# A change to a kernel

A Trainium2 kernel in raw Bass. Each change is traced through the code before it is run; then its result is given, and at the end why.

## The inputs

From the reference program:

~~~python
kernel_name = 'mk_xattn_ffn_d4_seqx_r4_2afb4a'
~~~

The reference program's inputs, by name, type and shape:

~~~text
x: float32 [16, 112, 256]
ctx_1024: float32 [16, 375, 256]
mask_1x1xSxS2_ik0: int32 [1, 1, 112, 375]
mask_SxS2_bk0: bool [112, 375]
L0_xattn_W_q: float32 [256, 256]
L0_xattn_b_q: float32 [256]
L0_xattn_W_k: float32 [256, 256]
L0_xattn_b_k: float32 [256]
L0_xattn_W_v: float32 [256, 256]
L0_xattn_b_v: float32 [256]
L0_xattn_W_o: float32 [256, 256]
L0_xattn_b_o: float32 [256]
L0_ffn_router_DE: float32 [256, 8]
L0_ffn_w1_eDF: float32 [8, 256, 704]
L0_ffn_w3_eDF: float32 [8, 256, 704]
L0_ffn_w2_eFD: float32 [8, 704, 256]
L0_ffn_ws1_DF: float32 [256, 704]
L0_ffn_ws3_DF: float32 [256, 704]
L0_ffn_ws2_FD: float32 [704, 256]
L1_xattn_Wq: float32 [256, 256]
L1_xattn_bq: float32 [256]
L1_xattn_Wk: float32 [256, 256]
L1_xattn_bk: float32 [256]
L1_xattn_Wv: float32 [256, 256]
L1_xattn_bv: float32 [256]
L1_ffn_gate_w: float32 [8, 256]
L1_ffn_W1: float32 [8, 384, 256]
L1_ffn_W2: float32 [8, 256, 192]
L1_ffn_Ws1: float32 [768, 256]
L1_ffn_Ws2: float32 [256, 384]
L2_xattn_Wq: float32 [1024, 256]
L2_xattn_Wk: float32 [1024, 256]
L2_xattn_Wv: float32 [1024, 256]
L2_xattn_Wo: float32 [256, 1024]
L2_xattn_bo: float32 [256]
L2_ffn_Wr: float32 [256, 8]
L2_ffn_br: float32 [8]
L2_ffn_W1: float32 [8, 256, 512]
L2_ffn_b1: float32 [8, 512]
L2_ffn_W2: float32 [8, 512, 256]
L2_ffn_b2: float32 [8, 256]
L3_xattn_Wq: float32 [256, 256]
L3_xattn_Wk: float32 [256, 256]
L3_xattn_Wv: float32 [256, 256]
L3_xattn_Wo: float32 [256, 256]
L3_ffn_router_w: float32 [8, 256]
L3_ffn_router_b: float32 [8]
L3_ffn_w1: float32 [8, 256, 1024]
L3_ffn_b1: float32 [8, 1024]
L3_ffn_w2: float32 [8, 1024, 256]
L3_ffn_b2: float32 [8, 256]
L3_ffn_gamma: float32 [256]
L3_ffn_beta: float32 [256]
~~~

## The kernel

This version passes the check below. Parts that the changes do not touch are left out, as marked.

~~~python
from contextlib import ExitStack
import concourse.bass as bass
import numpy as np
from concourse import mybir
F32 = mybir.dt.float32
F32R = mybir.dt.float32r
I32 = mybir.dt.int32
U8 = mybir.dt.uint8
U32 = mybir.dt.uint32
ALU = mybir.AluOpType
ACT = mybir.ActivationFunctionType
AX_X = mybir.AxisListType.X
P = 128
B = 16
S = 112
SK = 375
# ... lines 17 to 19 left out
D = 256
ND = D // P
E = 8
CHUNK = 4
NCH = B // CHUNK
TOK = CHUNK * S
# ... lines 26 to 33 left out
FFN = {
    0: dict(F=704, shared=1, K=1, gated=True),
    1: dict(F=192, shared=2, K=2, gated=True),
    2: dict(F=512, shared=0, K=2, gated=False),
    3: dict(F=1024, shared=1, K=0, gated=False),
# ... lines 39 to 60 left out
PLACE = {
    0: dict(up=WF_AT + SLOT1 - 22528, out=[TAB_AT], shared=WF_AT + SLOT1, hot=10240,
            back=[WF_AT + SLOT1 - 22528]),
    1: dict(up=WF_AT, out=[V_AT], shared=WF_AT + 6144, hot=10240, back=[10240, V_AT]),
    2: dict(up=10240, out=[18432, W2A_AT + 3 * 2048], b1=W2A_AT + 2048, b2=W2A_AT + 5 * 2048, hot=WF_AT + SLOT1 - 392,
# ... lines 66 to 71 left out
class Att:
    def __init__(self, L, sems, before):
        a = ATT[L]
        self.L, self.H, self.dh = L, a["H"], a["dh"]
# ... lines 76 to 82 left out
        self.masked = a["fill"] is not None
# ... lines 84 to 87 left out
        self.banks = [5, 6, 7] if self.stack else [6, 7]
        self.GB = len(self.banks)
        self.QG = min(4, self.NO)
        self.NV, self.NS = (8, 8) if self.H == 1 else (2, 2)
        self.moe = L < 3
        self.G = B * self.H
        self.plan = self.numbered(self.steps())
# ... lines 95 to 152 left out
    @staticmethod
    def numbered(steps):
        out = []
        n = 0
        for s in steps:
# ... lines 158 to 162 left out
    def steps(self):
# ... lines 164 to 264 left out
class Ffn:
    def __init__(self, L, sem):
        f = FFN[L]
        self.L, self.F = L, f["F"]
        self.NS, self.K = f["shared"], f["K"]
        self.tiles = ftiles(f["F"])
        self.NF = len(self.tiles)
        self.at_b1 = ND * self.F
        self.at_out = self.at_b1 + self.NF
        self.at_b2 = self.at_out + self.NF * D
# ... lines 275 to 278 left out
        self.mid = n("shared_mid_ready")
        self.out = n("shared_out_ready")
        self.used = n("shared_mid_used")
MOE_SEMS = dict(
    x_stored="tokens_stored", xT_ps="block_xT_psum", xT_sb="block_xT_sbuf", bhid="block_hidden_ready",
    bact="block_act_done", bmid="block_mid_ready", mT_ps="block_midT_psum", mT_sb="block_midT_sbuf",
    bout="block_out_steps", yb="block_out_sbuf", gathered="results_added", shid="moe_shared_hidden_ready",
    sact="moe_shared_act_done", smid="moe_shared_mid_ready", sout="moe_shared_out_steps",
    sadded="moe_shared_out_added")
class Moe:
    def __init__(self, L, sem, sems, before):
        f = FFN[L]
        self.L, self.F, self.gated, self.K, self.NS = L, f["F"], f["gated"], f["K"], f["shared"]
        self.NB = BLOCKS[L]
# ... lines 293 to 296 left out
        self.M = self.NB * self.G
# ... lines 298 to 303 left out
        self.at = PLACE[L]
        self.tiles = ftiles(self.F)
        self.NF = len(self.tiles)
        self.steps = [(q, c, t) for q in range(self.NS) for c in range(B // 2) for t in range(self.NF)]
        self.size = ND * 2 * self.F + self.NF * D
# ... lines 309 to 317 left out
        self.r_slots = n("router_slots")
        self.w_up = n("input_weights_landed")
        self.w_out = [n(f"output_weights_landed{k}") for k in range(2 if self.streamed else 1)]
        if not self.gated:
            self.w_b = n("biases_landed")
        if self.padded:
            self.pad = n("mid_pads_cleared")
        if self.NS:
            self.w_shared = n("shared_weights_landed")
            self.early_out = n("early_sums_out")
        (self.x_stored, self.xT_ps, self.xT_sb, self.bhid, self.bact, self.bmid, self.mT_ps, self.mT_sb, self.bout,
         self.yb, self.gathered, self.shid, self.sact, self.smid, self.sout, self.sadded) = (sems[k] for k in MOE_SEMS)
        self.bx, self.ys, self.back = sems["bx"], sems["ys"], sems["back"]
        totals = dict(x_stored=16 * B // 4, xT_ps=self.NB, xT_sb=self.NB, bhid=self.M, bact=self.M * self.gated,
                      bmid=self.M, mT_ps=self.M, mT_sb=self.M, bout=self.M, yb=self.NB, gathered=self.K * B,
                      shid=len(self.steps), sact=len(self.steps), smid=len(self.steps), sout=len(self.steps),
                      sadded=self.NS * B // 2)
        p = before
        self.end = {k: (p.end[k] if p else 0) + v for k, v in totals.items()}
        first = {k: (p.end[k] if p else 0) for k in totals}
        (self.x_stored0, self.xT_ps0, self.xT_sb0, self.bhid0, self.bact0, self.bmid0, self.mT_ps0, self.mT_sb0,
         self.bout0, self.yb0, self.gathered0, self.shid0, self.sact0, self.smid0, self.sout0, self.sadded0) =             (first[k] for k in MOE_SEMS)
        landings = lambda slots: [16 * len(range(k, self.NB, slots)) if k < slots else 0 for k in range(2 * NSLOT)]
        self.bx0 = p.bx_end if p else [0] * (2 * NSLOT)
        self.ys0 = p.ys_end if p else [0] * (2 * NSLOT)
        self.bx_end = [a + b for a, b in zip(self.bx0, landings(self.NX))]
# ... lines 344 to 356 stand in the diff
    def __init__(self, sem):
        self.dve = sem("ln_dve")
        self.act = sem("ln_std")
        self.xn = sem("ln_xn")
        self.ps = sem("ln_psum")
        self.xT = sem("ln_xT")
    def at(self, k):
        return (k + 1) // 2 * (2 * B + 2) + k // 2 * (B // 2 * (LN_STEPS + 2))
def build(nc, A):
    ctx = ExitStack()
    with ctx:
        sb = lambda name, shape, dt=F32: ctx.enter_context(nc.sbuf_tensor(name, shape, dt))
        sem = lambda name: ctx.enter_context(nc.semaphore(name))
        bank = [ctx.enter_context(nc.psum_tensor(f"bank{k}", [P, 512], F32)) for k in range(8)]
        x = sb("x", [S, B * D])
        xnT = sb("xnT", [P, ND, B * S])
        ident = sb("ident", [P, P])
        sel16 = sb("sel16", [P, 8])
        stats = sb("stats", [S, B, 6])
        mv = sb("mv", [S, B, 2])
        std = sb("std", [S, B])
        rstd = sb("rstd", [S, B])
        nmr = sb("nmr", [S, B])
        xn = sb("xn", [S, 2, 2, D])
        def within(at, name, shape, dt=F32):
            with nc.sbuf_tensor(f"below_{name}", [P, at], F32), nc.sbuf_tensor(name, shape, dt) as t:
# ... lines 383 to 391 left out
        def part(at, n, rows=P):
# ... lines 393 to 401 left out
        on = sb("on", [S, 1024])
        oT = sb("oT", [P, max(8 * S, 2 * 512)])
        mx = sb("mx", [S, 3])
        sums = sb("sums", [S, 2, 16])
# ... lines 406 to 418 left out
        STACK_DMAS = [2 * NSTACK * 16, NSTACK * 16]
# ... lines 420 to 423 left out
        hg = oT[:, 0:2 * 512].rearrange("p (b n) -> p b n", b=2)
        mid = sb("mid", [P, 2, TOK])
# ... lines 426 to 451 left out
        maski = mid[0:S, 1, 0:SK].bitcast(I32)
        lanei = mid[0:S, 0, 0:P].bitcast(I32)
        idi = mid[0:S, 0, P:P + 2 * B].bitcast(I32)
        sparei = mid[:, 0, 160:160 + max(BLOCKS)].bitcast(I32)
        rampi = mid[0:S, 0, 200:200 + max(BLOCKS)].bitcast(I32)
# ... lines 457 to 460 left out
        loaded = {k: sem(f"loaded_{k}") for k in ["x", "w0", "w1", "w2", "w3", "mask", "bias0", "bias1", "bo2",
# ... lines 462 to 468 left out
        for L in (0, 3):
# ... lines 470 to 480 left out
        for L in range(4):
# ... lines 482 to 488 left out
        for L in range(3):
# ... lines 490 to 524 left out
        def w_shared(f, q=0):
            at = f.at["shared"] + q * f.size
            n = ND * f.F
            up = [part(at + u * n, n).rearrange("p (k f) -> p k f", k=ND) for u in range(2)]
            return up, part(at + 2 * n, f.NF * D).rearrange("p (t n) -> p t n", n=D)
# ... lines 530 to 532 left out
        acc = [nc.dram_tensor(f"results{f.L}", (1 + 2 * B * S + f.NB * P, D), F32).ap() for f in ffn[:3]]
# ... lines 534 to 537 left out
        def ln_stats(dve, k, of):
# ... lines 539 to 547 left out
            dve.scalar_tensor_tensor(out=nmr[:, :], in0=mv[:, :, 0], scalar=-1.0, in1=rstd[:, :],
                                     op0=ALU.mult, op1=ALU.mult).then_inc(ln.dve, 1)
# ... lines 550 to 553 left out
        def ln_vector(dve, k):
            ln_stats(dve, k, xb)
            for pair in range(B // 2):
                if pair >= 2 and k != 2:
                    dve.wait_ge(ln.ps, k // 2 * (B // 2) + pair - 1)
                for bb in range(2):
                    b = 2 * pair + bb
                    ins = dve.tensor_scalar(xnl(k, b), xb(b), rstd[:, b:b + 1], nmr[:, b:b + 1],
                                            ALU.mult, ALU.add)
                ins.then_inc(ln.xn, 1)
        def ln_scalar(act, k):
            ln_std(act, k)
            for pair in range(B // 2):
                act.wait_ge(ln.ps, k // 2 * (B // 2) + pair + 1)
                act.activation(xnT[:, :, pair * 2 * S:(pair + 1) * 2 * S],
                               bank[pair % 2][:, 0:ND * 2 * S].rearrange("p (k t) -> p k t", k=ND),
                               ACT.Copy).then_inc(ln.xT, 1)
# ... lines 571 to 590 left out
        def fold_scalar(act):
            act.wait_ge(folded_ps, 1)
            act.activation(w_att(1, 2), bank[0][:, 0:ND * D].rearrange("p (d n) -> p d n", d=ND), ACT.Copy)
            act.activation(key_shift, bank[3][0:S, 0:D], ACT.Copy, scale=ATT[1]["scale"])
            act.activation(folded[:, 0:ND], bank[3][:, D:D + ND], ACT.Copy, scale=-ATT[1]["scale"])
            act.activation(folded[0:S, ND:ND + 1], bank[3][0:S, D + ND:D + ND + 1], ACT.Copy, scale=ATT[1]["scale"])\
                .then_inc(folded_sb, 1)
        def shift_rows(pool):
            pool.wait_ge(folded_sb, 1)
            done = 0
            for c in range(NCH):
# ... lines 602 to 605 left out
                pool.tensor_tensor(products, rows1[:, four, :], key_shift.unsqueeze(1).broadcast_to([S, CHUNK, D]),
                                   ALU.mult).then_inc(shifted, 1)
# ... lines 608 to 662 left out
        def freed_all(eng, t, kind, b):
            for k in range(t.GB):
                former = [s[5] for s in t.gens if s[1] == kind and s[2] == b and s[5] % t.GB == k]
                if former:
                    freed(eng, t, max(former))
# ... lines 668 to 670 left out
        def att_tensor(pe, t):
# ... lines 672 to 674 left out
            def gen(kind, b, o, h, n):
                dst = bank[t.banks[n % t.GB]]
# ... lines 677 to 816 left out
        def row_sum(t, b):
            return sums[:, b % 2, :] if t.H == 16 else sums[:, 0, b % t.NS:b % t.NS + 1]
        def att_vector(dve, t):
            L, H, dh, per = t.L, t.H, t.dh, t.per
            n_chain = t.ch0
            if t.masked:
                dve.wait_ge(loaded["mask"], 32)
                m = maski if L == 0 else maskb
                dve.tensor_scalar(maskf[:, :], m[:, :], 0.0, t.a["fill"], ALU.is_equal, ALU.mult)\
# ... lines 826 to 838 left out
                dve.tensor_tensor(fac[:, :], flag[:, 0:1], flag[:, 1:2], ALU.mult).then_inc(t.chain, 1)
# ... lines 840 to 864 left out
            if t.halves:
                dve.wait_ge(loaded["w2"], 64)
                for n in range(2):
                    halve(wH[:, n, 0, :], wH[:, n, 1, :], w2A[:, 1 + n, :], n * 2)
            def split(b, part):
# ... lines 870 to 875 left out
                if part and b:
                    former, n = (t.stacked8, STACK_DMAS[1]) if part == 2 else (t.stacked, STACK_DMAS[0])
                    dve.wait_ge(former[(b - 1) % 2], n * ((b - 1) // 2 + 1))
# ... lines 879 to 881 left out
            def gen(kind, b, o, h, n):
                src = bank[t.banks[n % t.GB]]
                if kind == "i":
# ... lines 885 to 888 left out
                    ins = dve.tensor_tensor(both, sums_of, both, ALU.mult)
# ... lines 890 to 895 left out
                if kind == "q" and t.stack:
# ... lines 897 to 899 left out
                    for j in range(t.NO):
                        out = queries[:, 0, j, :].rearrange("p (e s) -> p e s", e=2)
                        q2 = src[:, j * S:(j + 1) * S].unsqueeze(1).broadcast_to([P, 2, S])
                        if t.a["bq"]:
                            ins = dve.scalar_tensor_tensor(out=out, in0=q2, scalar=biasA[:, 0, j:j + 1],
                                                           in1=by_parity, op0=ALU.add, op1=ALU.mult)
                        else:
                            ins = dve.tensor_tensor(out, q2, by_parity, ALU.mult)
                elif kind == "q":
                    ins = dve.tensor_scalar(qmv(t, b)[:, o:o + t.QG, :],
                                            src[:, 0:t.QG * S].rearrange("p (o t) -> p o t", t=S),
                                            qscale, None, ALU.mult)
                elif kind == "v" and t.stack:
                    if b == 0 and o == 0:
                        dve.wait_ge(padded, 1)
                    ins = dve.tensor_tensor(pad_of(b, o), src[0:KT, 0:D].rearrange("p (j e d) -> p j e d", e=2, d=16),
                                            bvB[0:KT, :].rearrange("p (j e d) -> p j e d", e=2, d=16), ALU.add)
                elif kind == "o" and H == 1:
                    dve.wait_ge(bv_added, b // 2 + 1)
                    dve.wait_ge(t.chain, t.ch0 + b + 1)
                    ins = dve.scalar_tensor_tensor(out=xb(b), in0=src[0:S, 0:D], scalar=rinv[:, 0, b % 16:b % 16 + 1],
                                                   in1=xb(b), op0=ALU.mult, op1=ALU.add)
                elif kind == "o":
                    ins = dve.tensor_tensor(xb(b), src[0:S, 0:D], xb(b), ALU.add)
                else:
                    logits = src[0:S, 0:2 * E].rearrange("p (b e) -> p b e", e=E)
# ... lines 926 to 936 left out
            def row_norm(pair, i):
# ... lines 938 to 948 left out
                elif i == 3:
                    dve.wait_ge(rooted, L * (B // 2) + pair + 1)
                    ins = dve.scalar_tensor_tensor(out=nmr[:, two], in0=mv[:, two, 0], scalar=-1.0, in1=y,
                                                   op0=ALU.mult, op1=ALU.mult)
                else:
# ... lines 954 to 957 left out
                    for b in (2 * pair, 2 * pair + 1):
                        ins = dve.tensor_scalar(xnr(t, b), xb(b), rstd[:, b:b + 1], nmr[:, b:b + 1], ALU.mult, ALU.add)
# ... lines 960 to 962 left out
            def norm(b):
                c0 = n_chain + b * t.NC
                p = b % 2
                if H > 1:
                    dve.wait_ge(t.probs, t.h0 + (b + 1) * H)
                    dve.reciprocal(rinv[:, p, :], row_sum(t, b)).then_inc(t.chain, 1)
                    if t.stack:
                        dve.wait_ge(t.chain, c0 + 1)
                        dve.tensor_scalar(heads16.rearrange("p (h d) -> p h d", d=16),
                                          rinv[:, p, :].unsqueeze(2).broadcast_to([S, 16, 16]), fac[:, 0:1], None,
                                          ALU.mult).then_inc(t.chain, 1)
# ... lines 974 to 1021 left out
        def att_scalar(act, t):
# ... lines 1023 to 1025 left out
            def exponentials(g):
# ... lines 1027 to 1030 left out
                if H == 1 and b >= t.NS:
                    act.wait_ge(t.chain, t.ch0 + b - t.NS + 1)
                elif h == 0 and b >= t.NS:
                    act.wait_ge(t.norm, t.n0 + b - t.NS + 1)
                src = sm[:, g % 2, :] if t.masked else bank[g % 2][0:S, 0:SK]
                act.activation(pr[:, g % t.NR, :], src, ACT.Exp, bias=mx[:, g % t.NR:g % t.NR + 1], scale=-1.0,
                               accum_out=row_sum(t, b)[:, h:h + 1]).then_inc(t.probs, 1)
            def turned(g):
# ... lines 1039 to 1041 left out
                act.activation(pTb(t, g), bank[2 + g % 2][0:KT, 0:NKT * S], ACT.Copy).then_inc(t.pt_sbuf[0], 1)
            def summed_up(b):
# ... lines 1044 to 1046 left out
                act.activation(summedT(b), bank[4 + b % 2][:, 0:ND * S].rearrange("p (o t) -> p o t", t=S), ACT.Copy)\
                    .then_inc(t.norm, 1)
            def gen(kind, b, o, h, n):
                if kind in "or" or (kind == "q" and H > 1) or (kind == "v" and t.a["bv"]):
                    return
                src = bank[t.banks[n % t.GB]]
                act.wait_ge(t.gen_ready, t.g0 + n + 1)
                if kind == "q":
                    ins = act.activation(qall[:, o, b * S:b * S + TOK], src[:, 0:TOK], ACT.Identity,
                                         bias=folded[:, o:o + 1], scale=-t.a["scale"])
                elif kind == "k":
                    out = keys[:, 0, o, 0:SK] if t.stack else kTv(t, b)[:, o, :]
                    if t.stack and b:
                        former, m = (t.stacked8, STACK_DMAS[1]) if o else (t.stacked, STACK_DMAS[0])
                        act.wait_ge(former[(b - 1) % 2], m * ((b - 1) // 2 + 1))
                    if t.a["bk"]:
                        ins = act.activation(out, src[:, 0:SK], ACT.Identity, bias=biasA[:, 1, o:o + 1])
                    else:
                        ins = act.activation(out, src[:, 0:SK], ACT.Copy)
                elif kind == "v" and t.stack:
                    if b == 0 and o == 0:
                        act.wait_ge(padded, 2)
                    ins = act.activation(pad_of(b, o), src[0:KT, 0:D].rearrange("p (j e d) -> p j e d", e=2, d=16), ACT.Copy)
                elif kind == "v":
                    ins = act.activation(Vv(t, b)[:, o, h * t.VW:(h + 1) * t.VW], src[0:KT, 0:t.VW], ACT.Copy)
                elif kind == "i":
                    m = min(4, t.NO)
                    ins = act.activation(oT[:, o * S:(o + m) * S], src[:, 0:m * S], ACT.Copy)
                else:
                    ins = act.activation(xnT[:, :, (b - 1) * S:(b + 1) * S],
                                         src[:, 0:ND * 2 * S].rearrange("p (k t) -> p k t", k=ND), ACT.Copy)
# ... lines 1078 to 1159 left out
        def route(dve, f):
            L, K, NB = f.L, f.K, f.NB
            n = [0]
            def link(ins, mark=None, value=1):
                if mark is not None:
# ... lines 1165 to 1180 left out
            cmp2 = tab[:, 13 * 128:13 * 128 + NB * E].rearrange("p (j e) -> p j e", e=E)
            eb = tab[:, 16 * 128:16 * 128 + NB]
# ... lines 1183 to 1185 left out
            def pick(scores, top, first, top_mark=None, first_mark=None):
                link(dve.tensor_reduce(top, scores, AX_X, ALU.max), top_mark)
                link(tt(eq, scores, over(top), ALU.is_equal))
                link(tt(eq, eq, down[:, :].unsqueeze(1).broadcast_to([S, B, E]), ALU.mult))
# ... lines 1190 to 1193 left out
            else:
                if L == 1:
# ... lines 1196 to 1200 left out
                    link(tt(lg, rest, over(t1[4][:, :]), ALU.mult))
                pick(lg, t1[0][:, :], pick_of[0])
                link(dve.scalar_tensor_tensor(out=rest, in0=pick_of[0], scalar=-BIG, in1=lg,
                                              op0=ALU.mult, op1=ALU.add))
# ... lines 1205 to 1210 left out
            src, into = tot, [before, rest, before, cum]
            for d, dst in zip((1, 2, 4, 8), into):
                tt(dst[:, d:, :], src[:, d:, :], src[:, :B - d, :], ALU.add)
                link(dve.tensor_copy(dst[:, :d, :], src[:, :d, :]))
                src = dst
            link(dve.tensor_copy(cnt, cum[:, B - 1, :]))
            link(tt(cum, cum, tot, ALU.subtract))
            link(dve.scalar_tensor_tensor(out=cmp1, in0=ramp[:, 0:MAXB].unsqueeze(1).broadcast_to([S, E, MAXB]),
                                          scalar=float(P), in1=cnt.unsqueeze(2).broadcast_to([S, E, MAXB]),
                                          op0=ALU.mult, op1=ALU.is_lt))
# ... lines 1221 to 1225 left out
            link(ts(base, cur, float(P), None, ALU.mult))
            link(tt(cmp2, end.unsqueeze(1).broadcast_to([S, NB, E]),
                    ramp[:, 0:NB].unsqueeze(2).broadcast_to([S, NB, E]), ALU.is_le))
            link(dve.tensor_reduce(eb, cmp2, AX_X, ALU.add))
            link(ts(eb, eb, float(E - 1), None, ALU.min))
            link(dve.tensor_copy(ebi[:, 0:NB], eb))
            link(tt(full, bank[0][0:S, 0:B * E].rearrange("p (b e) -> p b e", e=E), cum, ALU.add))
            link(tt(full, full, base.unsqueeze(1).broadcast_to([S, B, E]), ALU.add))
            for k in range(K):
                link(tt(work, full, pick_of[k], ALU.mult))
                link(dve.tensor_reduce(pos[:, k * B:(k + 1) * B], work, AX_X, ALU.add))
            link(ts(blk[:, 0:KB], pos[:, 0:KB], 1.0 / P, 0.5 / P - 0.5, ALU.mult, ALU.add))
            link(ts(blk[:, 0:KB], blk[:, 0:KB], MAGIC, -MAGIC, ALU.add, ALU.add))
            link(dve.scalar_tensor_tensor(out=pos[:, 0:KB], in0=blk[:, 0:KB], scalar=-float(P), in1=pos[:, 0:KB],
                                          op0=ALU.mult, op1=ALU.add))
            link(tt(where, ramp[:, 0:NB].unsqueeze(1).broadcast_to([S, KB, NB]),
                    blk[:, 0:KB].unsqueeze(2).broadcast_to([S, KB, NB]), ALU.is_equal))
            if L == 0:
                dve.wait_ge(f.r_act, 1)
                link(tt(slot_where(f, 1), where, t1[1][:, :].unsqueeze(2).broadcast_to([S, KB, NB]), ALU.mult))
            link(tt(where, where, idp1[:, 0:KB].unsqueeze(2).broadcast_to([S, KB, NB]), ALU.mult), f.r_values)
# ... lines 1247 to 1252 left out
            ids, gone = slot_id[:, 0:NB], slot_cut[:, 0:NB]
            link(dve.tensor_copy(ids, bank[2][:, 0:NB]))
            if L == 0:
                link(dve.tensor_copy(slot_gate[:, :], bank[2][:, NB:2 * NB]))
            link(dve.scalar_tensor_tensor(out=gone, in0=ids, scalar=0.0, in1=spare[:, 0:NB], op0=ALU.is_equal, op1=ALU.mult))
            link(tt(gone, gone, ids, ALU.add))
            link(dve.tensor_copy(scatter_id[:, 0:NB], gone))
            if K == 2:
                link(ts(gone, ids, B * S + 0.5, -float(B * S), ALU.is_gt, ALU.mult))
                link(tt(ids, ids, gone, ALU.add))
            link(ts(ids, ids, -1.0, 0.0, ALU.add, ALU.max))
            link(dve.tensor_copy(gather_id[:, 0:NB], ids), f.r_slots)
            if L == 2:
# ... lines 1266 to 1268 left out
                link(tt(t1[5][:, :], t1[3][:, :], t1[4][:, :], ALU.mult))
        def slot_tables(f):
            w = 2 * f.NB if f.L == 0 else f.NB
            return tab[:, 17 * 128:17 * 128 + f.K * B * w].rearrange("p (i j) -> p i j", j=w)
        def slot_where(f, part_=0):
            return slot_tables(f)[:, :, part_ * f.NB:(part_ + 1) * f.NB]
# ... lines 1275 to 1290 left out
        def route_slots(pe, f):
# ... lines 1292 to 1294 left out
            for j in range(KB // 8):
                pe.wait_ge(f.r_hot, j + 1)
                for i in range(8):
                    ins = pe.matmul(bank[2][:, 0:2 * f.NB if f.L == 0 else f.NB], hot[j % 2][:, i, :], where[:, j * 8 + i, :],
                                    start=(j + i == 0), stop=(j * 8 + i == KB - 1))
                ins.then_inc(f.r_hot_used, 1)
        def moe_shared_load(sp, f):
            for q in range(f.NS):
                at = f.at["shared"] + q * f.size
                sp.dma_start(part(at, f.size), A[f"f{f.L}_shared"][q]).then_inc(f.w_shared, 16)
        def moe_weights(sp, f):
            size = E * ND * f.CW
            cuts = 4 if f.L != 1 else 1
            for k in range(cuts):
                a, b = size // cuts * k, size // cuts * (k + 1)
                sp.dma_start(part(f.at["up"] + a, b - a), A[f"f{f.L}_up"][:, a:b]).then_inc(f.w_up, 16)
            if f.L == 2:
                for k in range(2):
                    sp.dma_start(part(f.at["out"][k], 4096), A["f2_out"][k]).then_inc(f.w_out[0], 16)
                sp.dma_start(part(f.at["b2"], E * D), A["f2_b2"]).then_inc(f.w_b, 16)
        def moe_sync(sp, f):
            if f.streamed:
                sp.wait_ge(f.r_slots, 1)
                for n in range(f.NB):
                    expert = sp.value_load(ebi[0:1, n:n + 1], min_val=0, max_val=E - 1)
                    if n >= 2:
                        sp.wait_ge(f.bout, f.bout0 + (n - 1) * f.G)
                    sp.dma_start(part(f.at["out"][0] + n % 2 * f.NF * D, f.NF * D),
                                 A[f"f{f.L}_out"][bass.ds(expert, 1)].rearrange("e p n -> (e p) n"))\
                        .then_inc(f.w_out[n % 2], 16)
            for k in range(NSLOT):
                sp.wait_ge(f.ys[k], f.ys0[k] + 16 * len(range(k, f.NB, NSLOT)))
            for c in range(NCH):
                for k in range(f.K):
                    row = 1 + k * B * S + c * TOK
                    sp.dma_start(part(f.at["back"][k] + c * CHUNK * D, CHUNK * D, S).rearrange("p (b d) -> p b d", d=D),
                                 acc[f.L][row:row + TOK, :].rearrange("(b s) d -> s b d", s=S))\
                        .then_inc(f.back[c], 16)
        def early_products(pool, f):
# ... lines 1334 to 1348 stand in the diff
            def gather(n):
                if n >= f.NX:
                    pool.wait_ge(f.xT_ps, f.xT_ps0 + n - f.NX + 1)
                pool.indirect_dma_start(xblk(f, n), None, xnd[f.L][0:B * S, :],
                                        bass.IndirectOffsetOnAxis(ap=gather_id[:, n:n + 1], axis=0))\
                    .then_inc(f.bx[n % f.NX], 16)
            def scatter(n):
                pool.wait_ge(f.yb, f.yb0 + n + 1)
                pool.indirect_dma_start(acc[f.L][:, :],
                                        bass.IndirectOffsetOnAxis(ap=scatter_id[:, n:n + 1], axis=0),
                                        yblk(n), None).then_inc(f.ys[n % NSLOT], 16)
            pool.wait_ge(stage_done, 3 * (3 * f.L + 2))
            early_products(pool, f)
            for k in range(2):
                pool.wait_ge(f.x_stored[k], f.x_stored0 + 16 * B // 4)
            if f.padded:
                for k in ([2] if f.G == 3 else [0, 1]):
                    pool.memset(mid_of(f, k)[:, f.groups[-1][1]:], 0.0).then_inc(f.pad, 1)
            pool.wait_ge(f.r_slots, 1)
            for n in range(f.NX):
                gather(n)
            for n in range(f.NB):
                scatter(n)
                if n + f.NX < f.NB:
                    gather(n + f.NX)
        def xblk(f, n):
# ... lines 1375 to 1393 left out
        def moe_tensor(pe, f):
            G, M = f.G, f.M
            up = part(f.at["up"], E * ND * f.CW).rearrange("p (e n) -> p e n", e=E)
            outs = [part(a, E * 2 * D if f.L else 2 * f.NF * D).rearrange("p (e n) -> p e n", n=2 * D if f.L else f.NF * D)
                    for a in f.at["out"]]
            expert = {}
            def fetch(n):
                if n < f.NB:
# ... lines 1402 to 1409 left out
            def hidden(m):
                n, q = f.block(m)
                if q == 0:
                    pe.wait_ge(f.xT_sb, f.xT_sb0 + n + 1)
                if m >= 2:
                    pe.wait_ge(f.bmid, f.bmid0 + m - 1)
                o, w = f.groups[q]
                for k in range(ND):
                    at = k * f.CW + o * f.NU
                    ins = pe.matmul(bank[m % 2][:, 0:w * f.NU], xTb(n)[:, k, :],
                                    up[:, bass.ds(expert[n], 1), at:at + w * f.NU].rearrange("p e n -> p (e n)"),
                                    start=(k == 0), stop=(k == ND - 1))
                ins.then_inc(f.bhid, 1)
                if q == 0:
                    fetch(n + 1)
            def turn_mid(m):
                pe.wait_ge(f.bmid, f.bmid0 + m + 1)
                if f.gated and m >= 1:
                    pe.wait_ge(f.mT_sb, f.mT_sb0 + m)
                elif m >= 2:
                    pe.wait_ge(f.mT_sb, f.mT_sb0 + m - 1)
                for j in range(pieces(f, m % G)):
                    ins = pe.transpose(t_bank(f, m)[:, j * P:(j + 1) * P], mid_of(f, m)[:, j * P:(j + 1) * P], ident[:, :])
                ins.then_inc(f.mT_ps, 1)
            def out(m):
                n, q = f.block(m)
# ... lines 1436 to 1441 stand in the diff
                for j in range(J):
                    if f.streamed:
                        w2 = outs[0][:, n % 2, (q * 2 + j) * D:(q * 2 + j + 1) * D]
                    else:
                        w2 = outs[j // 2][:, bass.ds(expert[n], 1), j % 2 * D:(j % 2 + 1) * D].rearrange("p e n -> p (e n)")
                    ins = pe.matmul(bank[4 + n % 2][:, 0:D], midT_of(f, m)[:, j * P:(j + 1) * P], w2,
                                    start=(q + j == 0), stop=(q == G - 1 and j == J - 1))
                ins.then_inc(f.bout, 1)
            def shared_out(s):
                q, c, t = f.steps[s]
# ... lines 1452 to 1488 stand in the diff
                pe.wait_ge(f.w_out[0], 16 * f.L)
            if f.padded:
# ... lines 1491 to 1496 stand in the diff
                if m + 1 < M:
                    hidden(m + 1)
                    n, q = f.block(m + 1)
                    if q == 0 and n + 1 < f.NB:
                        turn(n + 1)
                if m < M:
                    turn_mid(m)
                if m:
                    out(m - 1)
                if m < M:
                    shared(f.fill[m])
# ... lines 1508 to 1514 stand in the diff
            def turned(n):
                act.wait_ge(f.xT_ps, f.xT_ps0 + n + 1)
                if n >= 2:
                    act.wait_ge(f.bhid, f.bhid0 + (n - 1) * G)
                act.activation(xTb(n), bank[X_BANK][:, 0:ND * P].rearrange("p (k t) -> p k t", k=ND), ACT.Copy)\
                    .then_inc(f.xT_sb, 1)
            def gate(m):
                w = f.groups[m % G][1]
                act.wait_ge(f.bhid, f.bhid0 + m + 1)
                if m >= 2:
                    act.wait_ge(f.bmid, f.bmid0 + m - 1)
                n = m // G
                scaled = dict(scale=slot_gate[:, n:n + 1]) if f.L == 0 else {}
                act.activation(hg_of(f, m)[:, 0:w], bank[m % 2][:, 0:w], ACT.Silu, **scaled).then_inc(f.bact, 1)
            def relu(m):
                act.wait_ge(f.mT_ps, f.mT_ps0 + m + 1)
                if m >= 2:
                    act.wait_ge(f.bout, f.bout0 + m - 1)
                act.activation(midT_of(f, m), t_bank(f, m)[:, :], ACT.Relu).then_inc(f.mT_sb, 1)
            def result(n):
                act.wait_ge(f.bout, f.bout0 + (n + 1) * G)
                if n >= NSLOT:
                    act.wait_ge(f.ys[n % NSLOT], f.ys0[n % NSLOT] + 16 * (n // NSLOT))
                act.activation(yblk(n), bank[4 + n % 2][:, 0:D], ACT.Copy).then_inc(f.yb, 1)
            def shared(steps):
                for s in steps:
                    w = f.tiles[f.steps[s][2]][1]
# ... lines 1542 to 1563 stand in the diff
            turned(0)
            if f.gated:
                gate(0)
            turned(1)
            for m in range(M + 1):
                if m + 1 < M:
                    if f.gated:
                        gate(m + 1)
                    n, q = f.block(m + 1)
                    if q == 0 and n + 1 < f.NB:
                        turned(n + 1)
                if not f.gated and m < M:
                    relu(m)
                if f.gated and m and m % G == 0:
                    result(m // G - 1)
                if m < M:
                    shared(f.fill[m])
            if f.L == 0:
                fold_scalar(act)
            shared(f.tail)
        def moe_vector(dve, f, into):
            G, M = f.G, f.M
            expert = {}
            b1 = b2 = None
            if not f.gated:
                b1 = part(f.at["b1"], E * 512).rearrange("p (e n) -> p e n", e=E)
                b2 = part(f.at["b2"], E * D).rearrange("p (e n) -> p e n", e=E)
            def fetch(n):
                if n < f.NB and not f.gated:
                    expert[n] = dve.value_load(ebi[0:1, n:n + 1], min_val=0, max_val=E - 1)
            def middle(m):
# ... lines 1595 to 1600 left out
                if f.L == 0:
                    n = m // G
                    dve.scalar_tensor_tensor(out=mid_of(f, m)[:, 0:w], in0=bank[m % 2][:, w:2 * w],
                                             scalar=slot_gate[:, n:n + 1], in1=hg_of(f, m)[:, 0:w],
                                             op0=ALU.mult, op1=ALU.mult).then_inc(f.bmid, 1)
                elif f.gated:
                    dve.tensor_tensor(mid_of(f, m)[:, 0:w], bank[m % 2][:, w:2 * w], hg_of(f, m)[:, 0:w], ALU.mult)\
                        .then_inc(f.bmid, 1)
                else:
                    dve.tensor_tensor(mid_of(f, m), bank[m % 2][:, :],
                                      b1[:, bass.ds(expert[m], 1), :].rearrange("p e n -> p (e n)"), ALU.add)\
                        .then_inc(f.bmid, 1)
                    fetch(m + 1)
            def turned(m):
                w = pieces(f, m % G) * P
                dve.wait_ge(f.mT_ps, f.mT_ps0 + m + 1)
                if m >= 2:
                    dve.wait_ge(f.bout, f.bout0 + m - 1)
                dve.tensor_copy(midT_of(f, m)[:, 0:w], t_bank(f, m)[:, 0:w]).then_inc(f.mT_sb, 1)
            def result(n):
                dve.wait_ge(f.bout, f.bout0 + n + 1)
                if n >= NSLOT:
                    dve.wait_ge(f.ys[n % NSLOT], f.ys0[n % NSLOT] + 16 * (n // NSLOT))
                dve.tensor_tensor(yblk(n), bank[4 + n % 2][:, 0:D],
                                  b2[:, bass.ds(expert[n], 1), :].rearrange("p e n -> p (e n)"), ALU.add)\
                    .then_inc(f.yb, 1)
            def shared_add(s):
                q, c, t = f.steps[s]
                if t != f.NF - 1:
                    return
                cc = q * (B // 2) + c
                dve.wait_ge(f.sout, f.sout0 + s + 1)
                if cc:
# ... lines 1634 to 1653 stand in the diff
            middle(0)
            for m in range(M + 1):
                if m + 1 < M:
                    middle(m + 1)
                if f.gated and m < M:
                    turned(m)
                if not f.gated and m:
                    result(m - 1)
# ... lines 1662 to 1668 stand in the diff
        def collect(dve, f):
            back = [part(a, B * D, S) for a in f.at["back"]]
            done = 0
            for c in range(NCH):
                dve.wait_ge(f.back[c], f.back0 + 16 * f.K)
                for k in range(f.K):
                    for b in range(c * CHUNK, (c + 1) * CHUNK):
                        src = back[k][:, b * D:(b + 1) * D]
                        if k:
                            dve.wait_ge(f.gathered, f.gathered0 + done - CHUNK + 1)
                        if f.L == 0:
                            ins = dve.tensor_tensor(xb(b), src, xb(b), ALU.add)
                        else:
                            g = t1[k] if f.L == 1 else t1[4 + k]
                            ins = dve.scalar_tensor_tensor(out=xb(b), in0=src, scalar=g[:, b:b + 1], in1=xb(b),
                                                           op0=ALU.mult, op1=ALU.add)
                        ins.then_inc(f.gathered, 1)
                        done += 1
                for j in range(CHUNK):
                    b = c * CHUNK + j
                    dve.wait_ge(f.gathered, f.gathered0 + done - CHUNK + 1 + j)
                    dve.bn_stats(stats[:, b, :], xb(b)).then_inc(ln.dve, 1)
        def shared_sync(sp, f):
            sp.dma_start(part(WF_AT + SLOT1, f.size), A[f"f{f.L}_shared"][0]).then_inc(f.w_landed, 16)
        def shared_tensor(pe, f):
            NF = f.NF
            up = wF[:, 1, 0:ND * f.F].rearrange("p (k f) -> p k f", k=ND)
            w2 = wF[:, 1, f.at_out:f.at_b2].rearrange("p (t n) -> p t n", n=D)
            pe.wait_ge(f.w_landed, 16)
            def hidden(s, c, t):
                o, w = f.tiles[t]
                if s >= 4:
                    pe.wait_ge(f.mid, s - 3)
                for k in range(ND):
                    m = pe.matmul(bank[s % 4][0:w, 0:TOK], up[:, k, o:o + w], xnT[:, k, c * TOK:(c + 1) * TOK],
                                  start=(k == 0), stop=(k == ND - 1))
                m.then_inc(f.hid, 1)
            steps = [(s, *divmod(s, NF)) for s in range(NCH * NF)]
            hidden(*steps[0])
            for n, (s, c, t) in enumerate(steps):
                if n + 1 < len(steps):
                    hidden(*steps[n + 1])
                w = f.tiles[t][1]
                if t == 0 and c >= 2:
                    pe.wait_ge(summed, (c - 1) * CHUNK)
                pe.wait_ge(f.mid, s + 1)
                for j in range(CHUNK):
                    m = pe.matmul(bank[4 + c % 2 * 2 + j // 2][0:S, j % 2 * D:(j % 2 + 1) * D],
                                  mid[0:w, s % 2, j * S:(j + 1) * S], w2[0:w, t, :],
                                  start=(t == 0 and j % 2 == 0), stop=(t == NF - 1), skip_group_check=True)
                m.then_inc(f.out if t == NF - 1 else f.used, 1)
        def shared_mid_free(eng, f, s):
            if s < 2:
                return
            chunk, t = divmod(s - 2, f.NF)
            if t == f.NF - 1:
                eng.wait_ge(f.out, chunk + 1)
            else:
                eng.wait_ge(f.used, chunk * (f.NF - 1) + t + 1)
        def shared_scalar(act, f):
            act.wait_ge(f.w_landed, 16)
            for s in range(NCH * f.NF):
                t = s % f.NF
                w = f.tiles[t][1]
                act.wait_ge(f.hid, s + 1)
                shared_mid_free(act, f, s)
                act.activation(mid[0:w, s % 2, :], bank[s % 4][0:w, 0:TOK], ACT.Relu,
                               bias=wF[0:w, 1, f.at_b1 + t:f.at_b1 + t + 1]).then_inc(f.mid, 1)
        def shared_vector(dve, f, into):
            for c in range(NCH):
                dve.wait_ge(f.out, c + 1)
                for j in range(CHUNK):
                    b = c * CHUNK + j
                    dve.tensor_tensor(into(b), bank[4 + c % 2 * 2 + j // 2][0:S, j % 2 * D:(j % 2 + 1) * D],
                                            into(b), ALU.add).then_inc(summed, 1)
                last_norm(dve, c, into)
        def last_norm(dve, c, into):
# ... lines 1746 to 1748 left out
            for b in range(c * CHUNK, (c + 1) * CHUNK):
                dve.wait_ge(summed, b + 1)
                dve.bn_stats(stats[:, b, :], into(b)).then_inc(normed, 1)
# ... lines 1752 to 1761 left out
            for b in range(c * CHUNK, (c + 1) * CHUNK):
                dve.scalar_tensor_tensor(out=into(b), in0=into(b), scalar=mv[:, b, 0:1], in1=gB[:, 0, :],
                                         op0=ALU.subtract, op1=ALU.mult).then_inc(centred, 1)
            dve.wait_ge(rooted, 4 * (B // 2) + c + 1)
            dve.wait_ge(beta_added, min(B // 2, (c + 1) * CHUNK // 2))
            for b in range(c * CHUNK, (c + 1) * CHUNK):
                dve.wait_ge(centred, b + 1)
                dve.scalar_tensor_tensor(out=xb(b), in0=into(b), scalar=rstd[:, b:b + 1], in1=xb(b),
                                         op0=ALU.mult, op1=ALU.add).then_inc(fin, 1)
# ... lines 1771 to 1777 left out
        def _(sp):
# ... lines 1779 to 1805 left out
            for k, n in enumerate(("q", "k", "v", "o")):
                sp.dma_start(w_att(2, k), A[f"a2_w{n}"]).then_inc(loaded["w2"], 16)
# ... lines 1808 to 1830 left out
        def _(pool):
# ... lines 1832 to 1848 left out
            nc.gpsimd.tensor_scalar(down[:, :], rampi[:, 0:E], -1.0, float(E), ALU.mult, ALU.add)\
# ... lines 1850 to 1911 left out
def layout(inp):
# ... lines 1913 to 1929 left out
    for L, u in ((0, "_"), (1, "")):
# ... lines 1931 to 1951 left out
    F = FFN[1]["F"]
    w1, w2, s1, s2 = (inp[f"L1_ffn_{n}"] for n in ("W1", "W2", "Ws1", "Ws2"))
# ... lines 1954 to 1956 left out
    A["f1_out"] = swap(w2).transpose(1, 0, 2).reshape(P, -1)
# ... lines 1958 to 1981 left out
~~~

## The check

Each version is built for the chip and then run in the instruction-level simulator with its race detector on. The run must end, and the outputs must be finite and agree with the reference within bounds. A version can fail by a data race, a semaphore race, a deadlock, NaN or inf, wrong values, a read of memory that it has not written, or a refusal by the build. The simulator fills memory that was never written with NaN and refuses most reads of bytes that still belong to an earlier tile. The race detector takes semaphore waits and drains, with what follows from them, as order. Queue order serves between TensorE's matmuls and transposes, except in the row-tile case below; on another engine it does not order a compute instruction's write after an earlier compute instruction's read, whatever the distance. It also counts as data races, when nothing orders them, two engines on one PSUM bank and 32-partition quadrant, reads included; two matmuls from different row tiles of one tiling mode into one bank and quadrant; and two Pool instructions in which different Q7 cores both read or both write the same 16 partitions, the cores being counted from each operand's start partition. A wait on an engine's compute instruction covers its earlier compute instructions. Most reads of SBUF or PSUM bytes last written under another tensor's name are refused, padding included.

## Change 1, to the kernel above

~~~diff
--- before.py
+++ after.py
@@ -344,13 +344,22 @@
         self.ys_end = [a + b for a, b in zip(self.ys0, landings(NSLOT))]
         self.back0 = p.back_end if p else 0
         self.back_end = self.back0 + 16 * self.K
-        early, lead, tail = {0: (3, 5, 5), 1: (4, 4, 8), 2: (0, 0, 0)}[L]
+        early, lead, tail = {0: (5, 5, 5), 1: (7, 2, 7), 2: (0, 0, 0)}[L]
         self.early = range(early)
         lead += early
         inner = len(self.steps) - lead - tail
         self.lead = range(early, lead)
         self.tail = range(lead + inner, len(self.steps))
         self.fill = [range(lead + m * inner // self.M, lead + (m + 1) * inner // self.M) for m in range(self.M)]
+        start, stop = lead, lead + inner
+        self.hidden_bank = [5 if (s < start and (start - s) % 2 == 0) or (s >= stop and (s - stop) % 2 == 0) else 6
+                            for s in range(len(self.steps))]
+        sums = [s // self.NF for s in (start, stop - 1)]
+        self.sum_bank = [4 if (cc < sums[0] and (sums[0] - cc) % 2) or (cc > sums[1] and (cc - sums[1]) % 2) else 7
+                         for cc in range(len(self.steps) // self.NF)]
+    @staticmethod
+    def former(banks, at):
+        return max((k for k in range(at) if banks[k] == banks[at]), default=None)
     def block(self, m):
         return divmod(m, self.G)
 class Ln:
@@ -1334,15 +1343,15 @@
             for s in f.early:
                 q, c, t = f.steps[s]
                 w = f.tiles[t][1]
-                if t == 0 and s:
-                    former = x[:, (c - 1) * 2 * D:c * 2 * D]
-                    pool.wait_ge(f.early_out, c)
-                    pool.tensor_tensor(former, early_sums(c - 1), former, ALU.add).then_inc(f.sadded, 1)
                 pool.wait_ge(f.sact, f.sact0 + s + 1)
                 if s >= 2:
                     pool.wait_ge(f.sout, f.sout0 + s - 1)
                 pool.tensor_tensor(mid[0:w, s % 2, 0:2 * S], hg[0:w, s % 2, 256:256 + 2 * S], hg[0:w, s % 2, 0:2 * S],
                                    ALU.mult).then_inc(f.smid, 1)
+                if t == 0 and s:
+                    former = x[:, (c - 1) * 2 * D:c * 2 * D]
+                    pool.wait_ge(f.early_out, c)
+                    pool.tensor_tensor(former, early_sums(c - 1), former, ALU.add).then_inc(f.sadded, 1)
         def early_sums(c):
             return part(BUF_AT + (NSLOT + c % 2 * 2) * D, 2 * D, S)
         def moe_gpsimd(pool, f):
@@ -1436,6 +1445,9 @@
                 pe.wait_ge(f.mT_sb, f.mT_sb0 + m + 1)
                 if q == 0 and n >= 2:
                     pe.wait_ge(f.yb, f.yb0 + n - 1)
+                elif q == 0 and f.NS:
+                    pe.wait_ge(f.smid, f.smid0 + f.lead.stop)
+                    pe.wait_ge(f.sadded, f.sadded0 + f.lead.stop // f.NF)
                 if f.streamed and q == 0:
                     pe.wait_ge(f.w_out[n % 2], 16 * (n // 2 + 1))
                 J = pieces(f, q)
@@ -1452,37 +1464,49 @@
                 up, w2 = w_shared(f, q)
                 w = f.tiles[t][1]
                 cc = q * (B // 2) + c
-                if t == 0 and cc >= 1:
-                    pe.wait_ge(f.sadded, f.sadded0 + cc)
+                if t == 0:
+                    former = f.former(f.sum_bank, cc)
+                    if former is not None:
+                        pe.wait_ge(f.sadded, f.sadded0 + former + 1)
+                    if s >= f.tail.start and f.sum_bank[cc] == 4:
+                        pe.wait_ge(f.yb, f.yb0 + f.NB)
                 pe.wait_ge(f.smid, f.smid0 + s + 1)
                 for j in range(2):
-                    ins = pe.matmul(bank[7][0:S, j * D:(j + 1) * D], mid[0:w, s % 2, j * S:(j + 1) * S], w2[0:w, t, :],
+                    ins = pe.matmul(bank[f.sum_bank[cc]][0:S, j * D:(j + 1) * D], mid[0:w, s % 2, j * S:(j + 1) * S], w2[0:w, t, :],
                                     start=(t == 0 and j == 0), stop=(t == f.NF - 1), skip_group_check=True)
                 ins.then_inc(f.sout, 1)
             def shared_hidden(s):
                 q, c, t = f.steps[s]
                 up, w2 = w_shared(f, q)
                 o, w = f.tiles[t]
-                if s >= 1:
-                    pe.wait_ge(f.smid, f.smid0 + s)
+                former = f.former(f.hidden_bank, s)
+                if former is not None:
+                    pe.wait_ge(f.smid, f.smid0 + former + 1)
+                if s == f.tail.start:
+                    pe.wait_ge(f.yb, f.yb0 + f.NB // 2 * 2)
                 for u in range(2):
                     for k in range(ND):
-                        ins = pe.matmul(bank[6][0:w, u * 2 * S:(u + 1) * 2 * S], up[u][:, k, o:o + w],
+                        ins = pe.matmul(bank[f.hidden_bank[s]][0:w, u * 2 * S:(u + 1) * 2 * S], up[u][:, k, o:o + w],
                                         xnT[:, k, c * 2 * S:(c + 1) * 2 * S],
                                         start=(u + k == 0), stop=(k == ND - 1), skip_group_check=True)
                 ins.then_inc(f.shid, 1)
             def shared(steps):
                 for s in steps:
+                    if s > f.lead.stop:
+                        shared_out(s - 1)
+                    shared_hidden(s)
+            def paired(steps):
+                for s in steps:
+                    shared_hidden(s)
                     if s:
                         shared_out(s - 1)
-                    shared_hidden(s)
             if f.NS:
                 pe.wait_ge(f.w_shared, 16 * f.NS)
-            shared(f.early[:f.L])
+            paired(f.early[:2 * f.L])
             route_counts(pe, f)
-            shared(f.early[f.L:])
+            paired(f.early[2 * f.L:])
             route_slots(pe, f)
-            shared(f.lead)
+            paired(f.lead)
             pe.wait_ge(f.r_slots, 1)
             pe.wait_ge(f.w_up, 16 * (4 if f.L != 1 else 1))
             if f.L:
@@ -1491,6 +1515,8 @@
                 pe.wait_ge(f.pad, 1 if G == 3 else 2)
             fetch(0)
             turn(0)
+            if f.NS:
+                shared_out(f.lead.stop - 1)
             hidden(0)
             turn(1)
             for m in range(M + 1):
@@ -1508,7 +1534,7 @@
             if f.L == 0:
                 fold_tensor(pe)
             if f.NS:
-                shared(f.tail)
+                paired(f.tail)
                 shared_out(len(f.steps) - 1)
         def moe_scalar(act, f):
             G, M = f.G, f.M
@@ -1542,22 +1568,23 @@
                     act.wait_ge(f.shid, f.shid0 + s + 1)
                     if s >= 2:
                         act.wait_ge(f.smid, f.smid0 + s - 1)
-                    act.activation(hg[0:w, s % 2, 0:2 * S], bank[6][0:w, 0:2 * S], ACT.Silu).then_inc(f.sact, 1)
+                    act.activation(hg[0:w, s % 2, 0:2 * S], bank[f.hidden_bank[s]][0:w, 0:2 * S], ACT.Silu).then_inc(f.sact, 1)
             def early(steps):
                 for s in steps:
                     q, c, t = f.steps[s]
                     w = f.tiles[t][1]
+                    src = bank[f.hidden_bank[s]]
+                    act.wait_ge(f.shid, f.shid0 + s + 1)
+                    if s >= 2:
+                        act.wait_ge(f.smid, f.smid0 + s - 1)
+                    act.activation(hg[0:w, s % 2, 0:2 * S], src[0:w, 0:2 * S], ACT.Silu)
+                    act.activation(hg[0:w, s % 2, 256:256 + 2 * S], src[0:w, 2 * S:4 * S], ACT.Copy).then_inc(f.sact, 1)
                     if t == 0 and s:
                         act.wait_ge(f.sout, f.sout0 + s)
                         if c >= 3:
                             act.wait_ge(f.sadded, f.sadded0 + c - 2)
-                        act.activation(early_sums(c - 1), bank[7][0:S, 0:2 * D], ACT.Copy).then_inc(f.early_out, 1)
-                    act.wait_ge(f.shid, f.shid0 + s + 1)
-                    if s >= 2:
-                        act.wait_ge(f.smid, f.smid0 + s - 1)
-                    act.activation(hg[0:w, s % 2, 0:2 * S], bank[6][0:w, 0:2 * S], ACT.Silu)
-                    act.activation(hg[0:w, s % 2, 256:256 + 2 * S], bank[6][0:w, 2 * S:4 * S], ACT.Copy)\
-                        .then_inc(f.sact, 1)
+                        act.activation(early_sums(c - 1), bank[f.sum_bank[c - 1]][0:S, 0:2 * D], ACT.Copy)\
+                            .then_inc(f.early_out, 1)
             route_scalar(act, f)
             early(f.early)
             shared(f.lead)
@@ -1634,20 +1661,30 @@
                     dve.wait_ge(f.sadded, f.sadded0 + cc)
                 for j in range(2):
                     b = 2 * c + j
-                    ins = dve.tensor_tensor(into(b), bank[7][0:S, j * D:(j + 1) * D], into(b), ALU.add)
+                    ins = dve.tensor_tensor(into(b), bank[f.sum_bank[cc]][0:S, j * D:(j + 1) * D], into(b), ALU.add)
                 ins.then_inc(f.sadded, 1)
+            def product(s):
+                w = f.tiles[f.steps[s][2]][1]
+                dve.wait_ge(f.sact, f.sact0 + s + 1)
+                if s >= 2:
+                    dve.wait_ge(f.sout, f.sout0 + s - 1)
+                if s == f.lead.start:
+                    dve.wait_ge(f.smid, f.smid0 + s)
+                dve.tensor_tensor(mid[0:w, s % 2, 0:2 * S], bank[f.hidden_bank[s]][0:w, 2 * S:4 * S],
+                                  hg[0:w, s % 2, 0:2 * S], ALU.mult).then_inc(f.smid, 1)
             def shared(steps):
                 for s in steps:
-                    if s:
+                    if s > f.lead.stop:
                         shared_add(s - 1)
-                    w = f.tiles[f.steps[s][2]][1]
-                    dve.wait_ge(f.sact, f.sact0 + s + 1)
-                    if s >= 2:
-                        dve.wait_ge(f.sout, f.sout0 + s - 1)
-                    dve.tensor_tensor(mid[0:w, s % 2, 0:2 * S], bank[6][0:w, 2 * S:4 * S], hg[0:w, s % 2, 0:2 * S], ALU.mult)\
-                        .then_inc(f.smid, 1)
+                    product(s)
+            def paired(steps):
+                for s in steps:
+                    product(s)
+                    shared_add(s - 1)
             route(dve, f)
-            shared(f.lead)
+            paired(f.lead)
+            if f.NS:
+                shared_add(f.lead.stop - 1)
             if not f.gated:
                 dve.wait_ge(f.w_b, 32)
             fetch(0)
@@ -1662,7 +1699,7 @@
                 if m < M:
                     shared(f.fill[m])
             if f.NS:
-                shared(f.tail)
+                paired(f.tail)
                 shared_add(len(f.steps) - 1)
                 dve.wait_ge(f.sadded, f.sadded0 + f.NS * B // 2)
             collect(dve, f)
~~~

### Trace

1. Hunks in order.
- Constants: early/lead/tail become (5,5,5) and (7,2,7). New tables are `hidden_bank` (5 or 6) and `sum_bank` (4 or 7), with the helper `former`.
- Pool `early_products`: the add into `x` moves behind the product of its step.
- PE `out(m)`: two new waits, on `smid` and `sadded`, for n < 2.
- PE `shared_out`, `shared_hidden`, `shared`, new `paired`: banks 4 to 7; waits through `former` and on `yb`. `shared(f.early[:f.L])` becomes `paired(f.early[:2 * f.L])`.
- PE: `shared_out(f.lead.stop - 1)` after `turn(0)`, and `paired(f.tail)`.
- ACT: reads from table banks; the copy into `early_sums` moves behind the step's two activations.
- DVE: `product`, `paired`, and an extra `shared_add(f.lead.stop - 1)`.

2. Tables by hand. `ftiles` is left out; 128-wide tiles give NF=6 for F=704 and NF=2 for F=192.
- L0: 48 steps, early 0..4, lead 5..9, inner 10..42, tail 43..47. Hidden banks: even s below 10 use 5, odd use 6; inner 6; 43→5, 44→6, up to 47→5. `sums`=[1,7], so cc 0 is on bank 4 and cc 1..7 on bank 7.
- L1: 32 steps, early 0..6, lead 7..8, inner 9..24, tail 25..31. Hidden banks: 0→6, 1→5, up to 8→6; inner 6; 25→5, up to 31→5. `sums`=[4,12]: cc 0,2 on 7; 1,3 on 4; 4..12 on 7; 13→4, 14→7, 15→4.
- L2 has no steps, and all ranges are empty.

3. Is each output step issued once? L0 on PE: hidden(0); hidden(1), out(0); through hidden(9), out(8). Then `turn(0)` and out(9). Inner 10 skips out because `s > f.lead.stop` is false; 11 issues out(10). After hidden(42), the tail gives hidden(43), out(42), through hidden(47), out(46), and the last line gives out(47). Every s occurs once. DVE adds follow the same pattern, and the `if t != f.NF - 1: return` test keeps one add per cc.

4. Hidden-bank reuse. hidden(2) on bank 5 in L0 has former 0 and waits `smid` ≥ 1. That product waits `sact`, which follows the Silu (and, in early, the Copy), so both readers of the bank are done. hidden(10) has former 9, hidden(11) has 10, hidden(43) has 8, hidden(44) has 42; each waits former+1. Closed by `pe.wait_ge(f.smid, f.smid0 + former + 1)`.

5. Banks 4 and 5 also hold block results (`bank[4 + n % 2]`). Can out(0) of the blocks hit a shared value still being read? For n=0 and n=1 the `elif` waits `smid` ≥ lead.stop (10 or 9), covering the bank 5 products, and `sadded` ≥ 1 (L0) or 4 (L1). L0 keeps cc 0 on bank 4: covered. L1 keeps cc 1 and 3 there: 4 covers cc 3. Can those counts be reached? L0: the lead's step 6 on DVE runs `shared_add(5)`. L1: step 8 runs `shared_add(7)`, cc 3. Both precede `middle(0)`, so no cycle forms.

6. The way back, in the tail. hidden(tail.start) is on bank 5 and waits `yb` ≥ NB//2*2. For odd NB the last odd block is NB-2, whose count is NB-1, exactly that value. Later bank 5 steps follow on PE. L1's cc 13 starts at s=26, which is ≥ 25 and on bank 4: waits `yb` ≥ NB. ACT issues `result` for the last block at m=M, before its tail. L0's tail has only cc 7, on bank 7. Nothing collides.

7. Sum banks and adds in L1. Pool adds cc 0,1,2 at s=2,4,6; DVE adds cc 3 at lead step 8. DVE's `shared_add(6)` at lead step 7 returns, since t=0. out(4), cc 2, waits `sadded` ≥ 1; out(6), cc 3, waits ≥ 2; out(8), cc 4, waits ≥ 3. ACT's copy of cc 1 reads bank 4 while out(4) writes bank 7. In the tail, out(28), cc 14, waits for cc 12, `sadded` ≥ 13; that add stands after product(26). out(30) waits for cc 13, added after product(28), and product(28) needs only `sout` ≥ 27. No circle.

8. Is the mix of Pool and DVE increments on `smid` ordered? The old DVE loop called `shared_add(s - 1)` ahead of the first lead product, but now the product comes first. `if s == f.lead.start: dve.wait_ge(f.smid, f.smid0 + s)` makes all Pool increments precede DVE's. For `sadded`, the cc wait of `shared_add` does the same (≥ 3 before DVE's first, in L1). ACT and PE waits name exact counts in that chain.

9. `mid` and `hg` slots. product(s) writes slot s%2 after `sout` ≥ s-1, so out(s-2) has read it. out(s-1) reads the other slot. Silu(s) waits `smid` ≥ s-1, so product(s-2) has read `hg`. Both hold at the early/lead, lead/inner and inner/tail seams: at lead/inner, product(10) waits `sout` ≥ 9, and out(8) is issued in the lead.

10. Does out(0) before `route_counts` in L1 hang? It needs Pool's product(0), hence ACT's early step 0, which follows `route_scalar`. Formerly only hidden(0) stood there, so the dependence is new. If `route_scalar` waited on anything made from the counts, PE and ACT would block each other. `route_scalar` is left out. The printed `route` for L1 uses `rest` and `t1[4]` to form `lg` before `pick`, and its later gates are `t1[0]` and `t1[1]`; the one later `f.r_act` wait shown is under `if L == 0`, and `early[:0]` is empty there. No printed line closes a cycle.

11. Early-sum order on ACT and Pool. At L1 s=6: ACT runs Silu(6) and the Copy, waits `sout` ≥ 6 (out(5), issued after hidden(6)), waits `sadded` ≥ 1, then copies cc 2 into slot 0, whose Pool reader for cc 0 is done. Pool runs product(6), waits `early_out` ≥ 3, then adds. PE's out(5) needs product(5) only. No cycle.

12. Does anything overwrite `early_sums(2)` while that last Pool add reads it? PE reaches `route_slots` having observed `smid` ≥ 6, which covers the adds of cc 0 and 1 but not cc 2, so `r_slots` does not order the add against Pool's gather DMAs. It matters only if `xblk` overlaps `BUF_AT + NSLOT*D`; `xblk` and `yblk` are left out. If these slots are the y blocks, ACT's first write follows `bout`, hence the new `sadded` ≥ 4 wait, and is safe. A fault here rests on an unseen address. `early_sums(1)` is also used for the first time; its bytes cannot be checked either.

13. Operands. PE writes PSUM as fp32, ACT and DVE read it, and Pool touches only SBUF, consistent with the Trainium skill's PSUM rules. DVE's two-input operations take one PSUM input each. `start` fires once per group and no other group shares its bank meanwhile, so first_mm's clearing of the bank (PSUM page) harms nothing.

14. Weighing. No certain fault appears. The remaining doubts are the gather overlap (a data race) and the route cycle (a hang), both on unseen lines. The riskiest new access is block output into banks 4 and 5 after shared work, closed by `pe.wait_ge(f.smid, f.smid0 + f.lead.stop)` and the `sadded` wait beside it. The forecast is a pass.

Verdict before the run: it passes the check (chance of passing: 73 in 100).

### Result

The version passed the check. It also gave the right result on a Trainium2 chip.

## Why change 1 passed

A near version failed with a semaphore race:

~~~text
SemaphoreRace: DVE (I-29757) increments semaphore 173:moe_shared_mid_ready from 5 to 6 and is not ordered after PE (I-5908)'s wait for it >= 5, which can be met by Pool (I-1368) (incremented it to 5) and also by this update: on hardware the wait may pass after either.
~~~

From that version to this one:

~~~diff
--- before.py
+++ after.py
@@ -1669,4 +1669,6 @@
                 if s >= 2:
                     dve.wait_ge(f.sout, f.sout0 + s - 1)
+                if s == f.lead.start:
+                    dve.wait_ge(f.smid, f.smid0 + s)
                 dve.tensor_tensor(mid[0:w, s % 2, 0:2 * S], bank[f.hidden_bank[s]][0:w, 2 * S:4 * S],
                                   hg[0:w, s % 2, 0:2 * S], ALU.mult).then_inc(f.smid, 1)
~~~

The weakest place is the handover of `smid` (`moe_shared_mid_ready`) from Pool, which multiplies the early steps, to DVE, which starts at the lead. Before the change one bank held all hidden products, and hidden step s waited `pe.wait_ge(f.smid, f.smid0 + s)`. The `sact` count that DVE awaits therefore already implied every earlier product.

With two banks the wait goes by `former`. In layer 0, hidden(5) is on bank 6, its former is 3, and it waits only for `smid` ≥ 4. ACT's step 5 also waits for 4, and DVE's `sout` ≥ 4 needs only out(3). Nothing there orders DVE's product(5) after Pool's product(4).

That is the near version's message: PE's wait for ≥ 5 (likely that of out(4), `f.smid0 + s + 1`) can be met by Pool's increment to 5 or by DVE's update, reported as 5 to 6. The rule, that a wait must not be one that either of two engines' unordered increments can meet, comes from the message.

The added lines `if s == f.lead.start:` and `dve.wait_ge(f.smid, f.smid0 + s)` make DVE wait for all five Pool increments. DVE can then no longer stand in for the missing one. This version passed the check and was right on the chip; no chip run of the near version is shown.

The trace in hindsight. The forecast was right, and step 8 quoted the guard at `f.lead.start` that the near version lacks, though step 14 does not weigh it and calls the block output into banks 4 and 5 the riskiest access. Its account of the older protection is thin: in old layer 0, `shared_add(2)` returned at once because t was 2, and the order came from the hidden step's `smid` wait. Step 13 is false in "no other group shares its bank meanwhile": the two column halves, u = 0 and 1 or j = 0 and 1, share a bank. They are safe because only the first matmul has `start` and the columns are disjoint. Step 2 took `ftiles` as a guess, step 10 rested on the unseen `route_scalar`, and step 12 on the unseen `xblk`. The pass shows neither the feared hang nor a reported overlap race in this version.

To carry over. When single buffering becomes double and one semaphore is incremented by two engines in turn, recount the waits at the handover: a wait for the former user of the bank no longer implies the preceding step's increment.
